# A change to a kernel

A Trainium2 kernel in raw Bass. Each change is traced through the code before it is run; then its result is given, and at the end why.

## The inputs

From the reference program:

~~~python
kernel_name = 'mk_recurrent_d2_jaxref_r8_3c6b36'
~~~

The reference program's inputs, by name, type and shape:

~~~text
L0_attn_x: float32 [4, 512, 256]
L0_attn_W_q: float32 [256, 256]
L0_attn_W_kv: float32 [256, 256]
L0_attn_W_o: float32 [256, 256]
L0_ffn_router_w: float32 [64, 256]
L0_ffn_w_gate: float32 [64, 256, 96]
L0_ffn_w_up: float32 [64, 256, 96]
L0_ffn_w_down: float32 [64, 96, 256]
L1_attn_norm_w: float32 [256]
L1_attn_wq: float32 [2048, 256]
L1_attn_wk: float32 [2048, 256]
L1_attn_wv: float32 [2048, 256]
L1_attn_wo: float32 [256, 2048]
L1_attn_qA: float32 [16, 256]
L1_attn_qB: float32 [2048, 16]
L1_attn_kA: float32 [16, 256]
L1_attn_kB: float32 [2048, 16]
L1_attn_vA: float32 [16, 256]
L1_attn_vB: float32 [2048, 16]
L1_attn_oA: float32 [16, 2048]
L1_attn_oB: float32 [256, 16]
L1_ffn_gate_w: float32 [16, 256]
L1_ffn_sgate_w: float32 [1, 256]
L1_ffn_w13: float32 [16, 352, 256]
L1_ffn_w2: float32 [16, 256, 176]
L1_ffn_shared_gate_up_w: float32 [1408, 256]
L1_ffn_shared_down_w: float32 [256, 704]
~~~

## The kernel

This version passes the check below. Parts that the changes do not touch are left out, as marked.

~~~python
from contextlib import ExitStack
import concourse.bass as bass
import numpy as np
from concourse import mybir
F32 = mybir.dt.float32
BF16 = mybir.dt.bfloat16
F16 = mybir.dt.float16
U32 = mybir.dt.uint32
I32 = mybir.dt.int32
ALU = mybir.AluOpType
ACT = mybir.ActivationFunctionType
AX = mybir.AxisListType
P = 128
T = 2048
NB, SEQ, D = 4, 512, 256
NT = T // P
TPB = SEQ // P
# ... lines 18 to 27 left out
H1, DH, RANK, WIN = 16, 128, 16, 64
GH = 4
NG = H1 // GH
SCALE = DH ** -0.5
RMS_EPS = 1e-6
E1, K1, F1, FS = 16, 4, 176, 704
FC = -(-FS // P)
XT = T * K1 // P + E1
XSLOTS = XT * P
KW = P + WIN
# ... lines 38 to 42 left out
def constants():
# ... lines 44 to 50 left out
    c["sides"] = np.stack([s < WIN, s >= WIN], 1)
# ... lines 52 to 64 left out
    ang = (np.arange(SEQ, dtype=np.float32)[None, :] * theta[:, None]).astype(np.float64)
    c["cos"] = DOWN * np.concatenate([np.cos(ang), np.cos(ang)], 0)
    c["sin"] = DOWN * np.concatenate([-np.sin(ang), np.sin(ang)], 0)
    q, k = s[:, None], np.arange(KW)[None, :] - WIN
    seen = (k <= q) & (k >= q - WIN + 1)
# ... lines 70 to 72 left out
def build(nc, io, dbg):
    ctx = ExitStack()
    with ctx:
# ... lines 76 to 97 left out
        sides = sb("sides", [P, 2])
# ... lines 99 to 161 left out
        AHEAD = 4
# ... lines 163 to 233 left out
        swap_rd = loop_sem("swap_rd", "act", 1, AHEAD)
        cos_rd = loop_sem("cos_rd", "dve", 1, AHEAD)
        sin_done = loop_sem("sin_done", "pool", 1, AHEAD)
# ... lines 237 to 242 left out
        pn_done = loop_sem("pn_done", "pool", 1, AHEAD)
        rs_done = loop_sem("rs_done", "dve", 1, AHEAD)
        pt_ps = loop_sem("pt_ps", "pe", 1, AHEAD)
        pt_rd = [loop_sem("pt_rd0", "act", 1, AHEAD), loop_sem("pt_rd1", "dve", 1, AHEAD)]
# ... lines 247 to 287 left out
        both = R1.take(E0, 2, 2 * CAP)
# ... lines 289 to 302 left out
        R1.at = at_one
# ... lines 304 to 313 left out
        R1.at = 127 * 256
# ... lines 315 to 318 left out
        R3.at = 0
        wqk_parts = R3.take(P, NG, 2 * DC * 512)
        R3.at = 512
# ... lines 322 to 334 left out
        qk_c = R6.take(P, 2, SEQ)
        qk_s = R6.take(P, 2, SEQ)
        qr = R6.take(P, 2, SEQ)
        kr = R6.take(P, 2, WIN + SEQ)
# ... lines 339 to 341 left out
        pp = [R6.take(P, TPB, KW) for _ in range(2)]
        pm = [R6.take(P, WIN + SEQ) for _ in range(2)]
        rs = R6.take(P, TPB)
        ri = R6.take(P, TPB)
        pT = R6.take(P, TPB, 3, WIN)
        oT = [R6.take(P, 2, GH, SEQ, dt=F16) for _ in range(2)]
# ... lines 348 to 359 left out
        R6.at = at_yg
# ... lines 361 to 370 left out
        R6.at = at_cnt
# ... lines 372 to 386 left out
        R6.at = at_prodA
        etmp = R6.take(1, XT, E1)
        R6.at = at_prodA
# ... lines 390 to 393 left out
        R6.at = at_prodA
        idxI, idxhi, idxlo = (R6.take(P, XT, dt=I32) for _ in range(3))
        empty = R6.take(P, XT)
        R6.at = at_end
        assert R6.at <= R6_tail
        R6.at = R6_tail
        cos = wvo[:, 2 * UNITS * 512:(2 * UNITS + 1) * 512]
        sin = R6.take(P, SEQ)
# ... lines 402 to 406 left out
        R6.at = at_group
# ... lines 408 to 414 left out
        R7.at = 2 * GU
        w13_raw = R7.take(P, E1, DC, 2 * F1)
        w2a = R7.take(P, E1, D)
        R7.at = max(R7.at, R6_gap)
# ... lines 419 to 421 left out
        R7.at = at_sgw + FS
# ... lines 423 to 426 left out
        R7.at = at_xb
        xb16 = R7.take(P, 2, TPB, 2, DC * P, dt=F16)
        assert R7.at <= R6_tail
        hsT = R7.take(P, FC, SEQ)
        w2b = R7.take(F1 - P, E1, D)
        sgs = R7.take(P, 2, SEQ)
# ... lines 433 to 445 left out
        def seen(eng, s, k, per=1):
# ... lines 447 to 513 left out
        def _(sp):
# ... lines 515 to 520 left out
            for t, name in ((ident[:, :], "ident"), (tri[:, :], "tri"), (iota[:, :], "iota"), (pid[:, :], "pid"), (sides[:, :], "sides"), (order, "order"), (norm_w[:, :], "norm_w")):
# ... lines 522 to 533 left out
            with sp.Fori(0, NT // 2) as i:
# ... lines 535 to 538 left out
                sp.dma_start(z_d[bass.ds(i * CLEAR, CLEAR), :].rearrange("(a p b) d -> p a (b d)", p=P, b=2),
                             zeros.unsqueeze(1).to_broadcast([P, CLEAR // (2 * P), 512])).then_inc(z_clear, 16)
# ... lines 541 to 552 left out
            for n in range(2, 4):
                sp.dma_start(z_d[n * NT * K0 // 4 * P:(n + 1) * NT * K0 // 4 * P, :].rearrange("(a p b) d -> p a (b d)", p=P, b=2),
                             zeros.unsqueeze(1).to_broadcast([P, NT * K0 // 8, 512])).then_inc(z_clear, 16)
# ... lines 556 to 559 left out
            for k, (long_part, short_part) in enumerate(((0, 0), (0, 1), (1, 0))):
                rows = slice(k * RANK, (k + 1) * RANK)
                sp.dma_start(long16[rows], long_d[long_part].rearrange("(q r) n -> r q n", q=4)).then_inc(factors_in, 16)
                sp.dma_start(short16[rows], short_d[short_part].rearrange("(q r) n -> r q n", q=4)).then_inc(factors_in, 16)
# ... lines 564 to 650 left out
        def _(pe):
# ... lines 652 to 728 left out
            def keep_clock(bank, n):
                for _ in range(n):
                    pe.matmul(ps[bank][:, :], ones_bf[:, :], ones_bf[:, :].unsqueeze(1).to_broadcast([P, 4, P]), start=True, stop=True)
# ... lines 732 to 861 left out
            def turn_probs(h):
                upto(pe, pn_done, h)
                for half in range(2):
                    upto(pe, pt_rd[half], h - 1)
                    for k in range(2):
                        at = WIN + (2 * half + k) * P
                        last = pe.transpose(ps[5 + half][:, k * P:(k + 1) * P], pm[h % 2][:, at:at + P], ident[:, :])
                    last.then_inc(pt_ps, 1)
            def attend(h):
# ... lines 871 to 874 left out
                upto(pe, pt_rd[0], h)
                for k in range(TPB):
                    if k == 2:
                        upto(pe, pt_rd[1], h)
                    n = min(KW, SEQ - k * P)
                    last = pe.matmul(ps[7][:, k * P:k * P + n], vv[gg][:, k, hh * DH:(hh + 1) * DH], flat(pT[:, k])[:, 0:n],
# ... lines 881 to 930 left out
            def shared_up(b, c):
                n, rows = FC * b + c, min(P, FS - c * P)
                upto(pe, hs_ready, n - 2)
                for g in range(2):
                    for d in range(DC):
                        for w, x in PARTS:
                            last = pe.matmul(ps[2 * (c % 2) + g][0:rows, :], sgw16[:, 2 * d + g, w, c * P:c * P + rows],
# ... lines 938 to 940 left out
            def shared_down(b, k, after_routed):
# ... lines 942 to 949 left out
                for c in range(FC):
                    rows = min(P, FS - c * P)
                    last = pe.matmul(ps[4 + k][:, 0:D], hsT[0:rows, c, k * P:(k + 1) * P], sdw[0:rows, c], start=(c == 0), stop=(c == FC - 1))
# ... lines 953 to 1022 left out
        def _(act):
# ... lines 1024 to 1027 left out
            def normed(t, u):
                free(act, xnT_ps, t)
                xn_stored.free(act, t, u)
                nc.scalar.activation(xn[:, u], row(x_sb[:, bass.ds(t, 1), :]), ACT.Identity,
                                     bias=nmr[:, bass.ds(t, 1)], scale=rstd[:, bass.ds(t, 1)]).then_inc(xn_ready, 1)
            def turned(t, u):
                done(act, xnT_ps, t)
                free(act, qkv_ps, t)
                nc.scalar.activation(flat(xnT[:, u]), ps[u][:, 0:D], ACT.Copy).then_inc(xnT_rd, 1)
            def qkv_out(t, u):
                done(act, qkv_ps, t)
                nc.scalar.activation(row(qkv[:, bass.ds(t, 1), :]), ps[2 + u][:, :], ACT.Copy).then_inc(qkv_rd, 1)
# ... lines 1040 to 1058 left out
            def sum_out(t, u):
# ... lines 1060 to 1062 left out
                nc.scalar.activation(cs[:, u], ps[u][:, 0:D], ACT.Copy).then_inc(cum_rd, 1)
            def spectral(t):
# ... lines 1065 to 1067 left out
                nc.scalar.activation(flat(yT[:, u]), ps[2 + u][:, 0:D], ACT.Copy).then_inc(yT_rd, 1)
# ... lines 1069 to 1071 left out
                nc.scalar.activation(s_sb[:, t], ps[4 + u][:, 0:D], ACT.Copy, scale=0.5).then_inc(s0_rd, 1)
            act.wait_ge(table0_mm, 1)
            for n in range(2):
                nc.scalar.activation(masks[:, n * 512:(n + 1) * 512], ps[6 + n][:, :], ACT.Copy).then_inc(masks_rd, 1)
# ... lines 1076 to 1084 left out
            stage_end(act, 2)
            def high_part(n):
                _, parts = unit(n)
                act.wait_ge(lora_add, n + 1)
                if n == 0:
                    act.wait_ge(z_clear, 16 * 10)
                nc.scalar.activation(parts[:, 0], sums[:, n % 4], ACT.Copy, scale=unit_scale(n)).then_inc(hi_done, 1)
            def rows_out(j):
                upto(act, xgT_ps, j)
                upto(act, gu_ps, j - 4)
                nc.scalar.activation(flat(xgT[:, j % 4]), ps[j % 2][:, 0:D], ACT.Copy).then_inc(xgT_rd, 1)
            def gate_out(j):
                upto(act, gu_ps, j)
                upto(act, hm_ready, j - 4)
                nc.scalar.activation(sg0[:, j % 4], ps[2 + j % 2][:, 0:F0], ACT.Silu).then_inc(sg_ready, 1)
            def turned_out(j):
                upto(act, hmT_ps, j)
                upto(act, y0_ps, j - 4)
                nc.scalar.activation(hmT[:, j % 4], ps[6][0:F0, 0:P], ACT.Copy).then_inc(hmT_rd, 1)
            for j in range(3):
                rows_out(j)
            for j in range(2):
                gate_out(j)
            turned_out(0)
            for j in range(PAIRS):
                if j + 3 < PAIRS:
                    rows_out(j + 3)
                if j + 2 < PAIRS:
                    gate_out(j + 2)
                if j + 1 < PAIRS:
                    turned_out(j + 1)
                for n in units_at((j - 1, "end"), (j, "mid")):
                    high_part(n)
            for n in units_at((PAIRS - 1, "end")):
                high_part(n)
            stage_end(act, 3)
            def half_gate(t):
                seen(act, mix_done, t)
                nc.scalar.activation(th[:, t % 2], mix[:, t % 2], ACT.Tanh, scale=0.5).then_inc(g_ready, 1)
            def roots(k, at):
                seen(act, var_ready, k)
                nc.scalar.activation(st[:, 2:4, at], st[:, 2:4, at], ACT.Sqrt).then_inc(std_ready, 1)
            def normed2(t, k):
                seen(act, stats_ready, k)
                seen(act, tr5_ps, t - 2)
                nc.scalar.activation(s_sb[:, t], x_sb[:, t], ACT.Identity, bias=nmr[:, t:t + 1], scale=rstd[:, t:t + 1])
                act.drain()
                nc.scalar.activation(hh2[:, t % 2], s_sb[:, t], ACT.Copy, scale=rms[:, t:t + 1]).then_inc(xn2_ready, 1)
            def turned_rows(t, bank):
                b, q = t // TPB, t % TPB
                seen(act, tr5_ps, t)
                if b >= 2:
                    act.wait_ge(kept[b - 2], 16 * 2 * TPB)
                nc.scalar.activation(hx[b % 2][:, q, 0], ps[bank][:, 0:2 * D], ACT.Copy, scale=UP_X)
                nc.scalar.activation(flat(xnT5[:, t % 2]), ps[bank][:, D:2 * D], ACT.Copy)
                act.drain().then_inc(tr5_rd, 1)
            half_gate(0)
            half_gate(1)
            half_gate(2)
            roots(1, slice(0, 2))
            half_gate(3)
            normed2(0, 0)
            normed2(1, 0)
            turned_rows(0, 0)
            roots(2, slice(2, TPB))
            turned_rows(1, 1)
            normed2(2, 1)
            normed2(3, 1)
            turned_rows(2, 0)
            turned_rows(3, 1)
            def swap(h):
                for s in range(2):
                    k = 2 * h + s
                    upto(act, cos_rd, k)
                    upto(act, rope_done, k - 2)
                    nc.scalar.activation(qk_s[0:64, s], ps[s][64:P, :], ACT.Copy)
                    nc.scalar.activation(qk_s[64:P, s], ps[s][0:64, :], ACT.Copy).then_inc(swap_rd, 1)
            def probs_out(h):
                upto(act, pt_ps, 2 * h)
                upto(act, ot_ps, h - 1)
# ... lines 1165 to 1172 stand in the diff
            def output_high(h):
                n, gg, hh = h // GH, h // GH % 2, h % GH
                if hh == 0:
                    upto(act, op_ps, 2 * n - 3)
                upto(act, ot_ps, h)
                nc.scalar.activation(oT[gg][:, 0, hh], ps[7][:, :], ACT.Copy, scale=UP_X).then_inc(ot_hi, 1)
            def exponentials(h, u):
                upto(act, sm_done, h)
                upto(act, pn_done, h - 2)
                upto(act, rs_done, h - 1)
                for q in range(TPB):
                    nc.scalar.activation(pp[u][:, q], sm[:, q], ACT.Exp, bias=mn[:, q:q + 1], scale=-1.0,
                                         accum_out=rs[:, q:q + 1])
                act.drain().then_inc(pe_done, 1)
            swap(0)
            for q in range(TPB):
                value_out(0, q)
            swap(1)
            exponentials(0, 0)
            def shared_high(n):
                act.wait_ge(ffn_in, 48)
                if n:
                    act.wait_ge(lo_done, 4 * UNITS + n)
                nc.scalar.activation(sgw16[:, n, 0], sgw[:, n], ACT.Copy, scale=UP_W).then_inc(hi_done, 1)
            for h in range(NH):
                for t in tiles_at(FOLLOW_AT, h - 1):
                    turned_rows(t, 2)
                if h + 2 < NH:
                    swap(h + 2)
                elif h == NH - 2:
                    shared_high(1)
                probs_out(h)
                if h == NH - 1:
                    shared_high(3)
                if h + 1 < NH:
                    exponentials(h + 1, (h + 1) % 2)
                if h == NH - 3:
                    shared_high(0)
                if h == NH - 2:
                    shared_high(2)
                if h + GH < NH:
                    value_out(h // GH + 1, h % GH)
                output_high(h)
                for t in tiles_at(SUM_AT, h):
                    half_gate(t)
                for t in tiles_at(SUM_AT, h - 1):
                    if t % TPB == TPB - 1:
                        roots(t // TPB + 2, slice(t - TPB + 1, t + 1))
                for t in tiles_at(FOLLOW_AT, h + 1):
                    normed2(t, t // TPB + 1)
                if h == T0 + 1:
                    act.wait_ge(exp5_in, 1)
                    nc.scalar.activation(flat(exA), flat(exA), ACT.Exp)
                    nc.scalar.activation(flat(w4[:, :, :]), flat(w4[:, :, :]), ACT.Exp)
                    nc.scalar.activation(sgA, lgA[:, :, E1], ACT.Exp, scale=-1.0)
                    act.drain().then_inc(exp5_done, 1)
                if 0 <= h - T0 - 10 < NCHUNK:
                    c = h - T0 - 10
                    act.wait_ge(picked, c + 1)
                    nc.scalar.activation(flat(ohtok[:, c % 2]), flat(ohhi1), ACT.Copy, scale=pid[:, 0:1]).then_inc(chunk_in, 1)
            stage_end(act, 4)
            def evacuate(dst, src):
                nc.scalar.activation(dst, src, ACT.Copy)
            def shared_gate(b, c):
                n, rows = FC * b + c, min(P, FS - c * P)
                upto(act, gus_ps, n)
                upto(act, hs_ready, n - 2)
                nc.scalar.activation(sgs[0:rows, c % 2], ps[2 * (c % 2)][0:rows, :], ACT.Silu, scale=DOWN).then_inc(sgs_ready, 1)
            for c in range(FC):
                shared_gate(0, c)
                for e in SPLIT_AFTER[c]:
                    if e == 0:
                        act.wait_ge(ffn_in, 48 + 16 * DC)
                    if e == E1 // 2:
                        act.wait_ge(w13_in, 16 * DC)
                    if e >= 2:
                        act.wait_ge(lo_done, 4 * UNITS + SGU + e - 1)
                    nc.scalar.activation(w13[:, e, 0], flat(w13_raw[:, e]), ACT.Copy, scale=UP_W).then_inc(hi_done, 1)
            def rows_out(j, u):
                upto(act, xsT_ps, j)
                upto(act, gu1_ps, j - 4)
                nc.scalar.activation(xsT[:, u, 0], ps[0][:, 0:D], ACT.Copy, scale=UP_X).then_inc(xsT_rd, 1)
            def gate_out(s_in, s_free, s_out, j, u):
                upto(act, s_in, j)
                upto(act, s_free, j - 2)
                nc.scalar.activation(sg1[:, u % 2], ps[1 + u][:, 0:F1], ACT.Silu, scale=DOWN).then_inc(s_out, 1)
            def h_out(s_in, s_free, s_out, j, u):
                upto(act, s_in, j)
                upto(act, s_free, j - 2)
                nc.scalar.activation(h1T[:, u, 0:P], ps[5][:, 0:P], ACT.Copy)
                nc.scalar.activation(h1T[0:F1 - P, u, P:2 * P], ps[5][0:F1 - P, P:2 * P], ACT.Copy)
# ... lines 1264 to 1288 left out
        def _(dve):
# ... lines 1290 to 1344 left out
            nc.vector.tensor_tensor(exA0, lgA0, mxA0[:, :, 0:1].to_broadcast([P, NT, E0]), ALU.subtract)
            nc.vector.tensor_tensor(ex8, mxA0, mxA0[:, :, 0:1].to_broadcast([P, NT, K0]), ALU.subtract)
# ... lines 1347 to 1376 left out
            nc.vector.tensor_tensor(ex8, ex8, rz[:, :].unsqueeze(2).to_broadcast([P, NT, K0]), ALU.mult)
# ... lines 1378 to 1386 left out
            nc.vector.tensor_tensor(exA0, exA0, rz[:, :].unsqueeze(2).to_broadcast([P, NT, E0]), ALU.mult).then_inc(share_ready, 1)
# ... lines 1388 to 1472 left out
                nc.vector.bn_stats(stat6[:, t, :], x_sb[:, t])
            def spreads(at):
                moments(at)
                dve.drain()
                nc.vector.tensor_scalar(tmpb[:, at], var[:, at], LN_EPS, None, ALU.subtract)
                nc.vector.reciprocal(rms[:, at], var[:, at])
                dve.drain()
                nc.vector.tensor_tensor(tmpb[:, at], tmpb[:, at], rms[:, at], ALU.mult)
                dve.drain()
                nc.vector.tensor_scalar(tmpb[:, at], tmpb[:, at], RMS_EPS, None, ALU.add).then_inc(var_ready, 1)
            def scales(k, at):
                seen(dve, std_ready, k)
                nc.vector.reciprocal(st[:, 0:2, at], st[:, 2:4, at])
                dve.drain()
                nc.vector.scalar_tensor_tensor(nmr[:, at], nmr[:, at], -0.5, rstd[:, at], ALU.mult, ALU.mult).then_inc(stats_ready, 1)
            def rows_low(t, bank):
                seen(dve, tr5_rd, t)
                part = hx[t // TPB % 2][:, t % TPB]
                nc.vector.scalar_tensor_tensor(part[:, 1], ps[bank][:, 0:2 * D], UP_X, part[:, 0], ALU.mult, ALU.subtract).then_inc(h_lo, 1)
            def best(t):
                nc.vector.max(mx5[:, t], lgA[:, t, 0:E1])
                dve.drain()
                nc.vector.max_index(mi5[:, t], mx5[:, t], lgA[:, t, 0:E1])
            summed(0)
            summed(1)
            finish(0)
            summed(2)
            finish(1)
            dve.wait_ge(wqk_out, 16 * NG)
            nc.vector.memset(kr[:, :, 0:WIN], 0.0)
            for u in range(2):
                nc.vector.memset(pm[u][0:WIN, SEQ:SEQ + WIN], 0.0)
            spreads(slice(0, 2))
            summed(3)
            finish(2)
            scales(1, slice(0, 2))
            finish(3)
            spreads(slice(2, TPB))
            rows_low(0, 0)
            scales(2, slice(2, TPB))
            rows_low(1, 1)
            rows_low(2, 0)
            rows_low(3, 1)
            dve.wait_ge(lg5_ps, 1)
            nc.vector.tensor_copy(flat(lgA[:, 0:TPB]), ps[3][:, 0:TPB * (E1 + 1)]).then_inc(lg5_rd, 1)
            dve.drain()
            for t in range(TPB):
                best(t)
            dve.wait_ge(tabs_in, 64)
            def cosine(h, s):
                upto(dve, proj_mm, 2 * h + s)
                upto(dve, rope_done, 2 * h + s - 2)
                nc.vector.tensor_tensor(qk_c[:, s], ps[s][:, :], cos, ALU.mult).then_inc(cos_rd, 1)
            def turned(h, u, s):
                upto(dve, sin_done, 2 * h + s)
                upto(dve, sc_ps, h - 2)
                dst = qr[:, u] if s == 0 else kr[:, u, WIN:WIN + SEQ]
                nc.vector.tensor_tensor(dst, qk_c[:, s], qk_s[:, s], ALU.add).then_inc(rope_done, 1)
            def masked(h):
                upto(dve, sc_ps, h)
                upto(dve, pe_done, h - 1)
                for t in tiles_at(FOLLOW_AT, h - 2):
                    nc.vector.tensor_copy(lgA[:, t], ps[4][:, 2 * KW:2 * KW + E1 + 1])
                if h - 1 == CHUNK0:
                    nc.vector.tensor_copy(idxf, ps[4][:, 2 * KW:2 * KW + XT])
                if 0 < h - 1 - CHUNK0 < NCHUNK:
                    nc.vector.tensor_tensor(idxf, idxf, ps[4][:, 2 * KW:2 * KW + XT], ALU.add)
                for q in range(TPB):
                    mask = mask0 if q == 0 else mask1
                    nc.vector.tensor_tensor_reduce(out=sm[:, q], in0=ps[3 + q // 2][:, (q % 2) * KW:(q % 2 + 1) * KW], in1=mask,
                                                   scale=-SCALE, scalar=3e38, op0=ALU.add, op1=ALU.min,
                                                   accum_out=mn[:, q:q + 1])
                dve.drain().then_inc(sm_done, 1)
            def inverse(h):
                upto(dve, pe_done, h)
                upto(dve, pn_done, h - 1)
                nc.vector.reciprocal(ri, rs).then_inc(rs_done, 1)
            def probs_out(h):
                upto(dve, pt_ps, 2 * h + 1)
                upto(dve, ot_ps, h - 1)
# ... lines 1553 to 1560 stand in the diff
                turned(h, h, 0)
                turned(h, h, 1)
            masked(0)
            inverse(0)
            def shared_low(n):
                dve.wait_ge(hi_done, 4 * UNITS + n + 1)
                nc.vector.scalar_tensor_tensor(sgw16[:, n, 1], sgw[:, n], UP_W, sgw16[:, n, 0], ALU.mult, ALU.subtract).then_inc(lo_done, 1)
            def running(a, b, step, n):
                for _ in range(2):
                    dve.drain()
                    nc.vector.tensor_tensor(b[:, step:n], a[:, step:n], a[:, 0:n - step], ALU.add)
                    nc.vector.tensor_copy(b[:, 0:step], a[:, 0:step])
                    a, b, step = b, a, 2 * step
            def counts_out():
                dve.wait_ge(counted, 1)
                nc.vector.tensor_copy(flat(rank), ps[2][:, 0:NT * E1])
                nc.vector.tensor_copy(flat(cnt[0]), ps[2][:, NT * E1:2 * NT * E1])
                dve.drain().then_inc(counted_rd, 1)
            def chunk(c):
                at = slice(CHUNK * c, CHUNK * (c + 1))
                seen(dve, chunk_in, c - 1)
                nc.vector.tensor_tensor(ohhi1, iota_bf[:, 0:XT].unsqueeze(1).to_broadcast([P, CHUNK, XT]),
                                        hiA[:, at].unsqueeze(2).to_broadcast([P, CHUNK, XT]), ALU.is_equal)
                dve.drain()
                nc.vector.tensor_tensor(ohcol[:, c % 2], ohhi1, colA[:, at].unsqueeze(2).to_broadcast([P, CHUNK, XT]), ALU.mult)
                nc.vector.tensor_tensor(ohlo1[:, c % 2], iota_bf[:, :].unsqueeze(1).to_broadcast([P, CHUNK, P]),
                                        loA[:, at].unsqueeze(2).to_broadcast([P, CHUNK, P]), ALU.is_equal).then_inc(picked, 1)
            def tables(k):
                if k == 1:
                    nc.vector.tensor_tensor(exA, lgA[:, :, 0:E1], mx5[:, :, 0:1].to_broadcast([P, NT, E1]), ALU.subtract)
                    nc.vector.tensor_tensor(w4[:, :, :], mx5[:, :, 0:K1], mx5[:, :, 0:1].to_broadcast([P, NT, K1]), ALU.subtract)
                    dve.drain().then_inc(exp5_in, 1)
                    nc.vector.tensor_copy(idA, mi5[:, :, 0:K1])
                    dve.drain()
                    for n in range(0, NT, 4):
                        nc.vector.tensor_tensor(ohA[:, n:n + 4].rearrange("p n k e -> p (n k) e"),
                                                iota_bf[:, 0:E1].unsqueeze(1).to_broadcast([P, 4 * K1, E1]),
                                                flat(idA[:, n:n + 4]).unsqueeze(2).to_broadcast([P, 4 * K1, E1]), ALU.is_equal)
                if k == 2:
                    nc.vector.tensor_tensor(mkA, ohA[:, :, 0], ohA[:, :, 1], ALU.add)
                    nc.vector.tensor_tensor(rank, ohA[:, :, 2], ohA[:, :, 3], ALU.add)
                    dve.drain()
                    nc.vector.tensor_tensor(mkA, mkA, rank, ALU.add)
                    dve.drain().then_inc(chosen, 1)
                if k == 4:
                    nc.vector.tensor_copy(flat(cnt[2]), flat(cnt[0]))
                    running(cnt[2], cnt[1], 1, NT)
                if k == 5:
                    running(cnt[2], cnt[1], 4, NT)
                    dve.drain()
                    nc.vector.tensor_scalar(ntl_i, cnt[2][:, NT - 1], float(P - 1), None, ALU.add)
                    dve.drain()
                    nc.vector.tensor_scalar(ntl_i, ntl_i, 7, None, ALU.arith_shift_right)
                if k == 6:
                    nc.vector.tensor_tensor(rank, rank, cnt[2], ALU.add)
                    nc.vector.tensor_copy(ntl[0], ntl_i)
                    nc.vector.tensor_copy(ntl[2], ntl_i)
                    running(ntl[2], ntl[1], 1, E1)
                    running(ntl[2], ntl[1], 4, E1)
                    dve.drain()
                    nc.vector.tensor_tensor(ntl[0], ntl[2], ntl[0], ALU.subtract)
                    nc.vector.tensor_tensor(rank, rank, cnt[0], ALU.subtract)
                    dve.drain()
                    nc.vector.tensor_scalar(ntl[0], ntl[0], float(P), None, ALU.mult)
                if k == 7:
                    nc.vector.tensor_tensor(etmp, iota[0:1, 0:XT].unsqueeze(2).to_broadcast([1, XT, E1]),
                                            ntl[2][0:1].unsqueeze(1).to_broadcast([1, XT, E1]), ALU.is_ge)
                    nc.vector.tensor_tensor(rank, rank, ntl[0].unsqueeze(1).to_broadcast([P, NT, E1]), ALU.add)
                    dve.drain()
                    nc.vector.tensor_reduce(etf, etmp, AX.X, ALU.add)
                    dve.drain()
                    nc.vector.tensor_scalar(etab[:, :], etf, float(E1 - 1), None, ALU.min)
                if k == 8:
                    for j in range(K1):
                        nc.vector.tensor_tensor(prodA[:, :, j], ohA[:, :, j], rank, ALU.mult)
                if k == 9:
                    nc.vector.tensor_reduce(dstA, prodA.rearrange("p n k e -> p (n k) e"), AX.X, ALU.add)
                    dve.drain()
                    nc.vector.tensor_copy(dstI, dstA)
                    dve.drain()
# ... lines 1641 to 1648 left out
                if k == 10 + NCHUNK:
# ... lines 1650 to 1664 left out
                    nc.vector.tensor_tensor(w4[:, :, :], w4[:, :, :], zA.unsqueeze(2).to_broadcast([P, NT, K1]), ALU.mult)
# ... lines 1666 to 1722 left out
            def shared_product(b, c):
                n, rows = FC * b + c, min(P, FS - c * P)
                upto(dve, sgs_ready, n)
                upto(dve, ys_ps, TPB * b - 1)
                nc.vector.scalar_tensor_tensor(hsT[0:rows, c], ps[2 * (c % 2) + 1][0:rows, :], DOWN, sgs[0:rows, c % 2], ALU.mult, ALU.mult).then_inc(hs_ready, 1)
# ... lines 1728 to 1764 left out
                dve.drain().then_inc(yr_used, 1)
            def shared_sum(t):
                k = t % TPB
                if t >= TPB:
                    upto(dve, ys_ps, t)
                src = sh0[:, k] if t < TPB else ps[4 + k][:, 0:D]
                nc.vector.scalar_tensor_tensor(mix1[:, t], src, gate1[:, t:t + 1], mix1[:, t], ALU.mult, ALU.add).then_inc(sum_done, 1)
            def result(t):
                u = t % 2
                seen(dve, g1_ready, t)
                nc.vector.tensor_tensor(g1[:, u], g1[:, u], s_sb[:, t], ALU.mult)
                dve.drain()
                nc.vector.tensor_tensor(mix1[:, t], x_sb[:, t], g1[:, u], ALU.add).then_inc(fin_ready, 1)
            for b in range(1, NB):
                for c in range(FC):
                    shared_product(b, c)
                    for t in RESULT_AT.get((b, c), ()):
                        shared_sum(t)
                        if t:
                            result(t - 1)
                    for t in ROUTED_AT.get((b, c), ()):
                        routed_sum(t)
            for t in LAST_BATCH:
                shared_sum(t)
                result(t - 1)
            result(NT - 1)
        @block.gpsimd
        def _(pool):
            credit(pool, "pool")
            nc.gpsimd.memset(zeros, 0.0)
            stage_end(pool, 0)
            with pool.Fori(0, NT // 2) as i:
                for u in range(2):
                    t = 2 * i + u
                    done(pool, qkv_rd, t)
                    free(pool, ss_ready, t)
                    a = row(qkv[:, bass.ds(t, 1), :])
                    rest(pool, "pool")
                    nc.gpsimd.tensor_tensor(sq[:, u], a, a, ALU.mult).then_inc(sq_ready, 1)
            stage_end(pool, 1)
            def normalise(t):
                pool.wait_ge(norm_ready, 1 if t < 2 else 2)
                a = qkv[:, t].rearrange("p (h k) -> p h k", k=HD0)
                nc.gpsimd.tensor_tensor(a, a, ss[:, t].unsqueeze(2).to_broadcast([P, 2 * H0, HD0]), ALU.mult).then_inc(qkn_ready, 1)
            normalise(0)
            normalise(1)
            for t in range(NT):
                if t + 2 < NT:
                    normalise(t + 2)
                if t < LATE:
                    upto(pool, cum_rd, t)
                    upto(pool, yT_ps, t - 2)
                    products(pool, nc.gpsimd, t, 0).then_inc(y_ready, 1)
            stage_end(pool, 2)
            def gather_rows(j):
                u = j % XGBUF
                if j >= XGBUF:
                    upto(pool, hm_ready, j - XGBUF)
                pool.indirect_dma_start(xg[:, u], None, xn_d, bass.IndirectOffsetOnAxis(ap=idx0[:, j:j + 1], axis=0)).then_inc(gathered[u], 16)
            def scatter_rows(j):
                upto(pool, y0_rd, j)
                pool.indirect_dma_start(z_d, bass.IndirectOffsetOnAxis(ap=put0[:, j:j + 1], axis=0), y0[:, j % 4], None,
                                        bounds_check=NT * K0 * P - 1, oob_is_err=False).then_inc(y0_out[j % 4], 16)
            for j in range(XGBUF):
                gather_rows(j)
            pool.wait_ge(z_clear, 16 * 10)
            for j in range(PAIRS):
                scatter_rows(j)
                if j + XGBUF < PAIRS:
                    gather_rows(j + XGBUF)
            for u in range(4):
                pool.wait_ge(y0_out[u], 16 * PAIRS // 4)
            stage_end(pool, 3)
            pool.wait_ge(tabs_in, 64)
            def sine(h):
                for s in range(2):
                    upto(pool, swap_rd, 2 * h + s)
                    nc.gpsimd.tensor_tensor(qk_s[:, s], qk_s[:, s], sin, ALU.mult).then_inc(sin_done, 1)
            def normalized(h, u):
                upto(pool, rs_done, h)
# ... lines 1845 to 1853 stand in the diff
            for h in range(NH):
                if h + 2 < NH:
                    sine(h + 2)
                if h + 1 < NH:
                    normalized(h + 1, (h + 1) % 2)
            stage_end(pool, 4)
            def gather_tile(j):
                upto(pool, xsT_ps, j - 4)
                pool.indirect_dma_start(xs[:, j % 4], None, xn2_d, bass.IndirectOffsetOnAxis(ap=idx1[:, j:j + 1], axis=0)).then_inc(gathered[j % 4], 16)
            def scatter_tile(j):
                upto(pool, y1_rd, j)
                pool.indirect_dma_start(z1_d, bass.IndirectOffsetOnAxis(ap=put1[:, j:j + 1], axis=0), y1s[:, j % 4], None,
                                        bounds_check=NT * K1 * P - 1, oob_is_err=False).then_inc(y0_out[j % 4], 16)
            for j in range(4):
                gather_tile(j)
            for j in range(XT):
                if j + 4 < XT:
                    gather_tile(j + 4)
                if j >= 3:
                    scatter_tile(j - 3)
            for j in range(XT - 3, XT):
                scatter_tile(j)
DEBUG = ()
def kernel(**inputs):
    import concourse.bacc as bacc
    from concourse.bass_utils import run_bass_kernel_spmd
    a = {k: np.ascontiguousarray(v) for k, v in inputs.items()}
    laid = {
        "x": a["L0_attn_x"].reshape(T, D),
        "wq0": a["L0_attn_W_q"], "wkv0": a["L0_attn_W_kv"], "wo0T": a["L0_attn_W_o"].T,
        "rtT": a["L0_ffn_router_w"].T,
        "wgu": np.stack([a["L0_ffn_w_gate"], a["L0_ffn_w_up"]], 0).reshape(2, PAIRS, 2, DC, P, F0)
        .transpose(1, 4, 2, 3, 0, 5).reshape(PAIRS, P, WGU),
        "wdn": a["L0_ffn_w_down"].reshape(PAIRS, 2, F0, D).transpose(0, 2, 1, 3).reshape(PAIRS, F0, WDN),
        "norm_w": a["L1_attn_norm_w"].reshape(DC, P).T,
        "wqT": a["L1_attn_wq"].T, "wkT": a["L1_attn_wk"].T, "wvT": a["L1_attn_wv"].T, "woT": a["L1_attn_wo"].T,
        "long": np.concatenate([a["L1_attn_oA"], a["L1_attn_vB"].T, a["L1_attn_qB"].T, a["L1_attn_kB"].T], 0),
        "short": np.concatenate([a["L1_attn_oB"].T, a["L1_attn_vA"], a["L1_attn_qA"], a["L1_attn_kA"]], 0),
        "gtT": np.concatenate([a["L1_ffn_gate_w"], a["L1_ffn_sgate_w"]], 0).T,
        "w13T": a["L1_ffn_w13"].transpose(2, 0, 1), "w2T": a["L1_ffn_w2"].transpose(0, 2, 1),
        "sguT": a["L1_ffn_shared_gate_up_w"].T, "sdT": a["L1_ffn_shared_down_w"].T,
    }
    laid.update(constants())
    laid = {k: np.ascontiguousarray(v) for k, v in laid.items()}
    nc = bacc.Bacc("TRN2", target_bir_lowering=False, num_devices=1)
    io = {k: nc.dram_tensor(f"in_{k}", v.shape, F32, kind="ExternalInput").ap() for k, v in laid.items()}
    io["out"] = nc.dram_tensor("out", (T, D), F32, kind="ExternalOutput").ap()
    build(nc, io, DEBUG)
    r = run_bass_kernel_spmd(nc, [{f"in_{k}": v for k, v in laid.items()}], core_ids=[0])
    return r.results[0]["out"].reshape(NB, SEQ, D)
~~~

## The check

Each version is built for the chip and then run in the instruction-level simulator with its race detector on. The run must end, and the outputs must be finite and agree with the reference within bounds. A version can fail by a data race, a semaphore race, a deadlock, NaN or inf, wrong values, a read of memory that it has not written, or a refusal by the build. The simulator fills memory that was never written with NaN and refuses most reads of bytes that still belong to an earlier tile. The race detector takes semaphore waits and drains, with what follows from them, as order. Queue order serves between TensorE's matmuls and transposes, except in the row-tile case below; on another engine it does not order a compute instruction's write after an earlier compute instruction's read, whatever the distance. It also counts as data races, when nothing orders them, two engines on one PSUM bank and 32-partition quadrant, reads included; two matmuls from different row tiles of one tiling mode into one bank and quadrant; and two Pool instructions in which different Q7 cores both read or both write the same 16 partitions, the cores being counted from each operand's start partition. A wait on an engine's compute instruction covers its earlier compute instructions. Most reads of SBUF or PSUM bytes last written under another tensor's name are refused, padding included.

## Change 1, to the kernel above

~~~diff
--- before.py
+++ after.py
@@ -1165,8 +1165,7 @@
                 a = ps[5][:, 0:2 * P].rearrange("p (t s n) -> p t s n", t=2, s=2)
                 nc.scalar.activation(pT[:, 0:2, 1], a[:, :, 1], ACT.Copy)
                 nc.scalar.activation(pT[:, 0:2, 0], a[:, :, 0], ACT.Copy, scale=sides[:, 0:1])
-                nc.scalar.activation(pT[:, 0:2, 2], a[:, :, 0], ACT.Copy, scale=sides[:, 1:2])
-                act.drain().then_inc(pt_rd[0], 1)
+                nc.scalar.activation(pT[:, 0:2, 2], a[:, :, 0], ACT.Copy, scale=sides[:, 1:2]).then_inc(pt_rd[0], 1)
             def value_out(n, q):
                 upto(act, v_ps, n * TPB + q)
                 nc.scalar.activation(vv[n % 2][:, q], ps[2][:, :], ACT.Copy, scale=DOWN).then_inc(v_rd, 1)
@@ -1553,8 +1552,7 @@
                 a = ps[6][:, 0:2 * P].rearrange("p (t s n) -> p t s n", t=2, s=2)
                 nc.vector.tensor_copy(pT[:, 2:4, 1], a[:, :, 1])
                 nc.vector.tensor_tensor(pT[:, 2:4, 0:3:2], a[:, :, 0].unsqueeze(2).to_broadcast([P, 2, 2, WIN]),
-                                        sides[:, :].unsqueeze(1).unsqueeze(3).to_broadcast([P, 2, 2, WIN]), ALU.mult)
-                dve.drain().then_inc(pt_rd[1], 1)
+                                        sides[:, :].unsqueeze(1).unsqueeze(3).to_broadcast([P, 2, 2, WIN]), ALU.mult).then_inc(pt_rd[1], 1)
             for h in range(2):
                 cosine(h, 0)
                 cosine(h, 1)
@@ -1845,9 +1843,9 @@
                 upto(pool, pt_ps, 2 * h - 3)
                 for side in range(2):
                     rows, at = slice(side * WIN, (side + 1) * WIN), side * WIN
-                    nc.gpsimd.tensor_tensor(pm[u][rows, at:at + SEQ].rearrange("p (t n) -> p t n", t=TPB), pp[u][rows, :, at:at + P],
-                                            ri[rows].unsqueeze(2).to_broadcast([WIN, TPB, P]), ALU.mult)
-                pool.drain().then_inc(pn_done, 1)
+                    last = nc.gpsimd.tensor_tensor(pm[u][rows, at:at + SEQ].rearrange("p (t n) -> p t n", t=TPB), pp[u][rows, :, at:at + P],
+                                                   ri[rows].unsqueeze(2).to_broadcast([WIN, TPB, P]), ALU.mult)
+                last.then_inc(pn_done, 1)
             sine(0)
             sine(1)
             normalized(0, 0)
~~~

### Trace

1. The hunks.
- Hunk 1, ScalarE `probs_out`: the drain goes; `pt_rd[0]` is incremented by the third activation. Touches `ps[5]`, `pT[:, 0:2]`, `sides`.
- Hunk 2, VectorE `probs_out`: the drain goes; `pt_rd[1]` is incremented by the `tensor_tensor`. Touches `ps[6]`, `pT[:, 2:4]`, `sides`.
- Hunk 3, Pool `normalized`: the drain goes; `pn_done` is incremented by the side 1 multiply. Touches `pm[u]`, `pp[u]`, `ri`.

2. Counts and operands. Each call still increments its semaphore once by 1, so every `upto` value stands. No shape, operand or allocation changes, and no wait is removed.

3. Hunk 1, other engines. `turn_probs(h)` has `upto(pe, pt_rd[half], h - 1)` before overwriting `ps[5]`; `attend(h)` has `upto(pe, pt_rd[0], h)` before reading `pT`. Does the third activation's increment cover the first two? The check states that a wait on an engine's compute instruction covers its earlier compute instructions, which settles both.

4. Hunk 1, same engine. The three activations write slots 1, 0, 2 of `pT[:, 0:2]`: disjoint. For h=0, 5 and the last head alike, `probs_out(h+1)` rewrites them after `upto(act, ot_ps, h)`; by its name that is the increment of `attend(h)`, which follows `pt_rd[0]` for h. That incrementing line is left out. Following ScalarE work (`exponentials`, `value_out`, `output_high`, `shared_high`) touches neither `pT` nor `ps[5]`. Did the drain order earlier work? `turned_rows` ends in its own drain, `exponentials` too. `swap(h+2)` precedes `probs_out(h)`; its rewrite of `qk_s[:, s]` waits `upto(act, rope_done, k - 2)`. `exponentials(h+1)` rewrites `pp` and `rs` under `pn_done` h-1 and `rs_done` h. None leans on the removed drain.

5. Hunk 2. PE's waits on `pt_rd[1]` are covered as in step 3. The copy writes slot 1, the multiply slots 0 and 2. VectorE's head loop order is left out. Printed same-engine hazards: `cosine` rewrites `qk_c[:, s]` after `upto(dve, rope_done, 2 * h + s - 2)`, a wait on its own reader; `masked` ends in a drain; `inverse` waits `pe_done` and `pn_done`. Several `tables(k)` steps end without a drain (k=1 writes `ohA`, k=2 reads it; k=8 writes `prodA`, k=9 reads it). Is the removed drain their only order? `masked` drains once per head as well and gives that order, provided the steps run one per head, which `h - T0 - 10` and `k == 10 + NCHUNK` suggest. The calling lines are left out, so no fault shows here.

6. Hunk 3, inside one call. Side 0 writes `pm[u][0:64, 0:512]`, side 1 writes `pm[u][64:128, 64:576]`; reads are the same row halves of `pp[u]` and `ri`. Disjoint partitions. Does `last` cover side 0? The Trainium skill, GPSIMD Engine Reference, warns that consecutive Pool instructions are no barrier between Q7 cores. Under the check's counting from the start partition, both sides use cores 0 to 3, and the check states that a wait on a compute instruction covers the engine's earlier compute instructions. PE's `upto(pe, pn_done, h)`, ScalarE's `upto(act, pn_done, h - 2)` and VectorE's `upto(dve, pn_done, h - 1)` are therefore met for both sides.

7. Hunk 3, across calls. The core rule needs a look. Side 1 operands start at partition 64, so partitions 64 to 79 count as core 0. `sine` works on `qk_s[:, s]` and `sin` from partition 0, so partitions 64 to 79 count as core 4. Pool order: `sine(0)`, `sine(1)`, `normalized(0)`, then `sine(2)`, `normalized(1)`, `sine(3)`, and so on. The drain stood directly between side 1 of `normalized(h)` and `sine(h+2)`.

8. What now orders `sine(h+2)` after `normalized(h)`? Its only wait is `upto(pool, swap_rd, 2 * h + s)`. For `sine(2)`: `swap_rd` 4, from `swap(2)`, which ScalarE issues in trip h=0 before `probs_out(0)`. `swap(2)` waits on `cos_rd` 4 and `rope_done` 2; ScalarE's earlier `exponentials(0, 0)` waits on `pn_done` -2. None is `pn_done` 0. For a middle trip, `swap(7)` follows `probs_out(4)`, hence `pt_ps` of head 4 and `pn_done` 4, not 5. A chain to `pn_done` 0 could only pass through `cos_rd` 4, that is PE's projection for head 2 or VectorE's loop order, both left out; the printed lines give none.

9. The reverse direction: `normalized(1)` after `sine(2)` waits on `rs_done` 1, which follows `masked(1)`; whether that follows `turned(2)` is in left-out lines, and the change does not alter it.

10. Weighing. Hunks 1 and 2 close on the check's covering rule. Hunk 3 removes the only printed order between side 1 of `normalized(0)` and `sine(2)`: core 0 and core 4 both read and both write partitions 64 to 79. The check's wording names partitions, not bytes, so differing tensors do not exempt the pair. The doubt is an unseen chain through `cos_rd`. The forecast is a data race on Pool, first at `sine(2)`.

Verdict before the run: it fails with a data race (chance of passing: 36 in 100).

### Result

The version failed with a data race.

~~~text
RaceCondition: Serialization hazard (Pool instruction with Q7 core 0 reading SBUF partitions 64-79 then Pool instruction with Q7 core 4 reading SBUF partitions 64-79): the earlier instruction is Pool instruction #175 and engine Pool is only synchronized with Pool instructions through #173 when the current instruction issues; two Q7 cores both reading, or both writing, the same 16 SBUF partitions at the same time can corrupt data and hang the Pool engine (seen on trn2 hardware). Make the Pool engine wait for the earlier instruction's completion before it issues the current one.
Earlier instruction:
I-19371 :  PL TensorTensor out=[dt.float32@arena_set+2189764:[[34048, 64], [1, 512]]] in=[dt.float32@arena_set+2188228:[[34048, 64], [192, 4], [1, 128]], dt.float32@arena_set+2190856:[[34048, 64], [1, 4], [0, 128]]] op=AluOpType.mult  update:S[pn_done]++1
Current instruction:
I-19373 :  PL TensorTensor wait:S[swap_rd]>=9 out=[dt.float32@arena_set+1024:[[34048, 128], [1, 512]]] in=[dt.float32@arena_set+1024:[[34048, 128], [1, 512]], dt.float32@arena_set+24512:[[34048, 128], [1, 512]]] op=AluOpType.mult  update:S[sin_done]++1
~~~

## Trying a fix

Steps 7, 8 and 10 found it. The earlier instruction is side 1 of `normalized` on `pm[0]` (core 0), the current one `sine` with `s = 0` (core 4), both reading partitions 64-79. `swap_rd>=9` does not cover it. `sine(h)` needs `pn_done` of head h - 2.

~~~diff
--- before.py
+++ after.py
@@ -1836,4 +1836,5 @@
             pool.wait_ge(tabs_in, 64)
             def sine(h):
+                upto(pool, pn_done, h - 2)
                 for s in range(2):
                     upto(pool, swap_rd, 2 * h + s)
~~~

Pool now waits for the increment on side 1 of `normalized(h - 2)`, already issued, before `sine(h)`, so no deadlock arises. Negative heads follow the pattern of `exponentials`. The next `pn_done` increment comes after the wait, so no semaphore race is added. All three attached increments stay. The remaining risk is a second fault from the ScalarE or VectorE drains, since VectorE's head loop is partly left out. Passing is likelier. Chance of passing: 77 in 100.

The patched version passed the check.

The run confirms that Pool's own wait on `pn_done` closes the fault and that the removed ScalarE and VectorE drains hid no fault that the check sees; the patched version was not run on a chip. The patch cures the fault. It gives up the overlap of `sine(h)` with `normalized(h - 2)`. On Pool the wait stands where the drain stood, between side 1 of `normalized(h - 2)` and `sine(h)`, so there it gives back most of the removed order; only the last two `normalized` calls have no `sine` after them. The printed code shows no other place to mend.

## Why change 1 failed

The rule comes from the check and the message: Q7 cores count from each operand's start partition, and two different cores may not both read, or both write, the same 16 partitions unordered. Different tensors do not exempt a pair. In the passing kernel `pool.drain()` protected these lines by holding Pool itself; an increment signals completion but holds only an engine that waits on it. The message reports corruption and hangs on trn2.

The trace in hindsight. Steps 7 and 8 decided it and hold.

Step 4 is false in "the last head alike, `probs_out(h+1)` rewrites them": the loop ends at `NH - 1`, so no such call follows the last head.

Steps 4 (`ot_ps`), 5 (`tables` calls), 8 (chain through `cos_rd`) and 9 rested on left-out lines. The message shows that no chain ordered the reported pair. The patched version keeps the ScalarE and VectorE drains removed, so the `tables` doubt of step 5 raises no fault in the simulator. The trace named no second fault.

To carry over. When a Pool drain is replaced by an increment on the last instruction, compare the operands' start partitions in the Pool instructions before the drain with those after it. If two different cores, counted from those starts, would both read or both write the same 16 partitions, even on unrelated tensors, the check needs a drain or a wait chain that holds Pool itself between them.
